# A change to a kernel

A Trainium2 kernel in raw Bass. Each change is traced through the code before it is run; then its result is given, and at the end why.

## The inputs

From the reference program:

~~~python
kernel_name = 'mk_lm_tower_d1_tok_ids1024_r4_aff61f'
~~~

The reference program's inputs, by name, type and shape:

~~~text
x: int32 [4, 1024]
L0_tok_weights: float32 [1026, 256]
L0_attn_w_attn: float32 [768, 256]
L0_attn_w_proj: float32 [256, 256]
L0_ffn_w1: float32 [1024, 256]
L0_ffn_b1: float32 [1024]
L0_ffn_w2: float32 [256, 1024]
L0_ffn_b2: float32 [256]
~~~

## The kernel

This version passes the check below. Parts that the changes do not touch are left out, as marked.

~~~python
from contextlib import ExitStack
import concourse.bass as bass
from concourse import mybir
ALU = mybir.AluOpType
ACT = mybir.ActivationFunctionType
AX = mybir.AxisListType
BF16 = mybir.dt.bfloat16
F32 = mybir.dt.float32
I32 = mybir.dt.int32
U32 = mybir.dt.uint32
P = 128
PAD_IDX = 1.0
SEP_ID = 4.0
HEADS = 16
SLOT = 32
RG = P // SLOT
LN_EPS = 1e-5
QMAX = 127.0
MIN_RANGE = 1e-6
MIN_MEAN = 1e-8
ROUND = 12582912.0
MASKED = -1e30
NO_CAP = 1e9
def lm_tower_kernel(nc, tokens, table, w_attn, w_proj, w1, b1, w2, b2, out):
    B, T = tokens.shape
    C = table.shape[1]
    D = C // HEADS
    DV = D + 1
    HID = w1.shape[0]
    NT = T // P
    KC = C // P
    HC = HID // P
    G4 = HEADS // RG
    HALF = P // 4 // 2
    RLAST = P - SLOT
    TAIL = T - P
    assert (P, KC, G4, RG, B) == (128, 2, 4, 4, 4)
    with ExitStack() as ctx:
        def sb(name, shape, dt):
            return ctx.enter_context(nc.sbuf_tensor(name, shape, dt))
        def sem(name):
            return ctx.enter_context(nc.semaphore(name))
        h = sb("h", [P, B, NT, C], F32)
        zqT = sb("zqT", [P, KC, B * T], BF16)
        w1T = sb("w1T", [P, KC, HID], BF16)
        w2T = sb("w2T", [P, HC, C], BF16)
        gq = sb("gq", [P, 2, HC, 512], BF16)
        identf = sb("identf", [P, P], F32)
        identb = sb("identb", [P, P], BF16)
        ones3 = sb("ones3", [SLOT, P], BF16)
        b1T = sb("b1T", [P, HC], F32)
        b1s = sb("b1s", [P, HC], F32)
        b2p = sb("b2p", [SLOT, C], BF16)
        sc = sb("sc", [P, 32], F32)
        gm = sb("gm", [P, B * HC], F32)
        gbuf = sb("gbuf", [P, B, HC, T], F32)
        arena = gbuf[:, :, :, :].rearrange("p b c t -> p (b c t)")
        z = arena[:, (B - 1) * HC * T:].rearrange("p (b t c) -> p b t c", b=B, t=NT)
        side = sb("side", [P, T + 384], F32)
        gqf = gq[:, :, :, :].rearrange("p i c n -> p (i c n)").bitcast(F32)
        zqf = zqT[:, :, :].rearrange("p k n -> p (k n)").bitcast(F32)
        areas = {"arena": arena[:, :(B - 1) * HC * T], "z": arena[:, (B - 1) * HC * T:], "side": side[:, :],
                 "gq": gqf, "zqT": zqf}
        top = {n: 0 for n in areas}
        def carve(words, dt=F32, area="arena"):
            a = areas[area][:, top[area]:top[area] + words]
            top[area] += words
            assert top[area] <= areas[area].shape[1], area
            return a if dt == F32 else a.bitcast(dt)
# ... lines 70 to 76 left out
        w2q = carve(KC * HID // 2, BF16).rearrange("p (o c) -> p o c", c=HID)
        wqkT = carve(KC * 2 * HEADS * SLOT).rearrange("p (k s n) -> p k s n", k=KC, s=2)
        wvT = carve(KC * C).rearrange("p (k n) -> p k n", k=KC)
        wpT = carve(KC * C).rearrange("p (k n) -> p k n", k=KC)
        w1row = carve(C)
        iota = carve(T, area="side")
        zq = gqf.bitcast(BF16).rearrange("p (b n) -> p b n", b=B)
        xf, notpad, valid, sepj = (carve(T, area="zqT")[0:B, :] for _ in range(4))
        xs, lastsep, pos = sepj.bitcast(I32), notpad, xf
        bat = carve(8)[0:B, :]
        idx = carve(B * NT, U32)
        nbi = carve(8, I32)
        xh = carve(B * C).rearrange("p (b c) -> p b c", b=B)
# ... lines 90 to 92 left out
        prob = carve(2 * HEADS * P).rearrange("p (i r g k) -> p i r g k", i=2, r=RG, g=G4)
# ... lines 94 to 109 left out
        gtab = carve(C, area="gq")
        mcount = carve(TAIL, area="gq")
        den = carve(TAIL, area="gq")
        rtab = carve(TAIL, area="gq")
        stats = carve(B * NT * 6, area="side").rearrange("p (n s) -> p n s", s=6)
        mv = carve(B * NT * 2, area="side").rearrange("p (n s) -> p n s", s=2)
        rstd = carve(B * NT)
        zm = carve(NT)
        b2f = carve(C, area="gq")[0:3, :]
        b2r = carve(C, area="gq")[0:3, :]
        b2h = carve(3 * C // 2, BF16, area="gq")[0:3, :].rearrange("p (i c) -> p i c", i=3)
        b2s = carve(2 * C)[0:3, :].rearrange("p (i c) -> p i c", i=2)
        ones = carve(P)
        wsum = carve(4)
# ... lines 124 to 137 left out
        ps = ctx.enter_context(nc.psum_tensor("ps", [P, 8, 512], F32))
        ATT_SC, ATT_INV, EXP_SC, OUT_SC = 0, 2, 4, 5
        W_MAX, W_ALL, W_SC, W_INV = 6, 8, 10, 12
        Z_MAX, Z_ALL, Z_SC, Z_INV, S1 = 14, 15, 16, 17, 18
        G_MAX, G_ALL, G_SC, G_INV, S2 = 19, 20, 21, 22, 23
        RMAGIC, MARK = 24, 25
        def col(i, n=1):
            return sc[:, i:i + n]
        s_x, s_wa, s_wp, s_row, s_w1, s_w2, s_b1, s_b2, s_fill = [
            sem(n) for n in ("s_x", "s_wa", "s_wp", "s_row", "s_w1", "s_w2", "s_b1", "s_b2", "s_fill")]
# ... lines 148 to 150 left out
        s_dch = sem("s_dch")
# ... lines 152 to 188 left out
        s_h2 = sem("s_h2")
        s_rows = sem("s_rows")
        s_cols = sem("s_cols")
        s_bd = sem("s_bd")
        s_G = sem("s_G")
        s_Gev = sem("s_Gev")
        s_R = sem("s_R")
        s_tail = sem("s_tail")
        s_ht = sem("s_ht")
        s_mv = sem("s_mv")
        s_rstd = sem("s_rstd")
        s_zmax = sem("s_zmax")
        s_zall = sem("s_zall")
        s_s1 = sem("s_s1")
        s_zr = sem("s_zr")
        s_zq = sem("s_zq")
        s_zT = sem("s_zT")
        s_zTev = sem("s_zTev")
        s_h1 = sem("s_h1")
        s_gelu = sem("s_gelu")
        s_gred = sem("s_gred")
        s_gmax = sem("s_gmax")
        s_gall = sem("s_gall")
        s_s2 = sem("s_s2")
        s_gr = sem("s_gr")
        s_gq = sem("s_gq")
        s_o = sem("s_o")
        s_fin = sem("s_fin")
        s_out = sem("s_out")
# ... lines 218 to 226 left out
        def standing_wait(eng, s, value):
            eng.compute_val(value)
            eng.wait_ge(s_nb, 1)
            eng.wait_ge(s, value)
        def later_tiles(eng, begin, tile):
            eng.wait_ge(s_nb, 1)
            most = eng.value_load(nbi[0:1, B:B + 1], min_val=1, max_val=NT)
            with eng.If(most > 1):
                tiles, count = eng.alloc_register("tiles"), eng.alloc_register("count")
                eng.reg_mov(tiles, 0)
                eng.reg_mov(count, 0)
                begin()
                with eng.Fori(0, B) as b:
                    active = eng.value_load(nbi[0:1, bass.ds(b, 1)], min_val=1, max_val=NT)
                    with eng.Fori(1, NT) as t:
                        with eng.If(active > t):
                            n = eng.snap(tiles, min_val=0, max_val=B * NT)
                            tile(b, t, n, count)
                            eng.reg_add(tiles, tiles, 1)
                        eng.nop()
                    eng.nop()
                eng.nop()
        def key_blocks(eng, t, count, unit):
            with eng.Fori(0, t) as kb:
                unit(kb, eng.snap(count, min_val=0, max_val=B * NT * NT), False)
                eng.reg_add(count, count, 1)
            unit(t, eng.snap(count, min_val=0, max_val=B * NT * NT), True)
            eng.reg_add(count, count, 1)
        block = ctx.enter_context(nc.Block())
        @block.sync
        def _(sp):
            sp.dma_start(xs, tokens).then_inc(s_x, 16)
            sp.dma_start(b1r, b1.rearrange("(c p) -> c p", p=P)).then_inc(s_b1, 16)
            sp.dma_start(wa, w_attn.rearrange("(o p) c -> p o c", p=P)).then_inc(s_wa, 16)
            sp.dma_start(wp, w_proj.rearrange("(o p) c -> p o c", p=P)).then_inc(s_wp, 16)
            sp.dma_start(w1row, table[1:2, :].broadcast_to([P, C])).then_inc(s_row, 16)
            sp.dma_start(w1f.rearrange("p (o c) -> p o c", c=C),
                         w1.rearrange("(o p) c -> p o c", p=P)).then_inc(s_w1, 16)
            sp.dma_start(w2f.rearrange("p (o c) -> p o c", c=HID),
                         w2.rearrange("(o p) c -> p o c", p=P)).then_inc(s_w2, 16)
            sp.dma_start(b2f, b2.rearrange("(a c) -> a c", a=1).broadcast_to([3, C])).then_inc(s_b2, 16)
            sp.wait_ge(s_row, 16)
            for b in range(B):
                sp.dma_start(h[:, b, 1:, :], w1row.unsqueeze(1).broadcast_to([P, NT - 1, C])).then_inc(s_fill, 16)
            for n in range(2 * B):
                sp.wait_ge(s_fin, n + 1)
                b, t0 = n // 2, NT // 2 * (n % 2)
                sp.dma_start(out[b, t0 * P:(t0 + NT // 2) * P, :].rearrange("(t p) c -> p t c", p=P),
                             h[:, b, t0:t0 + NT // 2, :]).then_inc(s_out, 16)
            sp.wait_ge(s_out, 16 * 2 * B)
        @block.gpsimd
        def _(pool):
            chain = [0]
            def link(ins):
                chain[0] += 1
                ins.then_inc(s_pch, 1)
                pool.wait_ge(s_pch, chain[0])
            g = nc.gpsimd
            g.iota(iota, [[1, T]], base=0, channel_multiplier=0,
                   allow_small_or_imprecise_dtypes=True).then_inc(s_iota, 1)
            link(g.memset(identf[:, :], 0.0))
            g.affine_select(identf[:, :], identf[:, :], [[-1, P]], ALU.not_equal, 1.0, base=0,
                            channel_multiplier=1).then_inc(s_const, 1)
            pool.wait_ge(s_const, 1)
            g.tensor_copy(identb[:, :], identf[:, :]).then_inc(s_const, 1)
            g.memset(ones, 1.0).then_inc(s_const, 1)
            g.memset(wqkT.rearrange("p k s n -> p (k s n)"), 0.0).then_inc(s_const, 1)
# ... lines 294 to 301 left out
            link(g.memset(halves, -0.5))
            pool.wait_ge(s_idx, 1)
            for b in range(B):
                g.indirect_dma_start(h[:, b, 0, :], None, table,
# ... lines 306 to 321 left out
            g.tensor_tensor(rstd[:, 0:B], rstd[:, 0:B], halves[:, 0:B], ALU.pow).then_inc(s_rstd1, 1)
            pool.wait_ge(s_wmax, 1)
            g.partition_all_reduce(col(W_ALL, 2), col(W_MAX, 2), P, bass.bass_isa.ReduceOp.max).then_inc(s_wsc, 1)
            pool.wait_ge(s_wsc, 2)
            pool.wait_ge(s_w1, 16)
            link(g.tensor_scalar(w1f, w1f, col(W_INV), ROUND, ALU.mult, ALU.add))
            g.tensor_scalar(w1q.rearrange("p o c -> p (o c)"), w1f, -ROUND, 1.0, ALU.add,
                            ALU.mult).then_inc(s_w1q, 1)
            pool.wait_ge(s_w2, 16)
            link(g.tensor_scalar(w2f, w2f, col(W_INV + 1), ROUND, ALU.mult, ALU.add))
            g.tensor_scalar(w2q.rearrange("p o c -> p (o c)"), w2f, -ROUND, 1.0, ALU.add,
                            ALU.mult).then_inc(s_w2q, 1)
            def begin():
                pool.wait_ge(s_job, 4)
                pool.wait_ge(s_w1q, 1)
                pool.wait_ge(s_w2q, 1)
                g.memset(vals.rearrange("p t n -> p (t n)"), 1.0).then_inc(s_Bones, 1)
            def tile(b, t, n, count):
                standing_wait(pool, s_Bh, n + 1)
                g.tensor_copy(idxblk, idx[:, bass.ds(t * B + b, 1)]).then_inc(s_Bidx, 1)
                standing_wait(pool, s_Bidx, n + 1)
                g.indirect_dma_start(hblk, None, table,
                                     bass.IndirectOffsetOnAxis(ap=idxblk, axis=0)).then_inc(s_Bemb, 16)
                standing_wait(pool, s_Bmv, n + 1)
                g.tensor_scalar(brstd, bmv[:, 1:2], LN_EPS, None, ALU.add).then_inc(s_Bvar, 1)
                standing_wait(pool, s_Bvar, n + 1)
                g.tensor_tensor(brstd, brstd, halves[:, 0:1], ALU.pow).then_inc(s_Brstd, 1)
            later_tiles(pool, begin, tile)
            for t in range(NT):
                pool.wait_ge(s_mv, t + 1)
                link(g.tensor_scalar(rstd[:, B * t:B * t + B], mv[:, B * t:B * t + B, 1], LN_EPS, None, ALU.add))
                g.tensor_tensor(rstd[:, B * t:B * t + B], rstd[:, B * t:B * t + B], halves[:, 0:B],
                                ALU.pow).then_inc(s_rstd, 1)
            pool.wait_ge(s_zmax, 1)
            g.partition_all_reduce(col(Z_ALL), col(Z_MAX), P, bass.bass_isa.ReduceOp.max).then_inc(s_zall, 1)
            pool.wait_ge(s_gmax, 1)
            g.partition_all_reduce(col(G_ALL), col(G_MAX), P, bass.bass_isa.ReduceOp.max).then_inc(s_gall, 1)
        @block.scalar
        def _(act):
            a = nc.scalar
            def job(n, dst):
                act.wait_ge(s_job, n + 1)
                src = ps[:, 6 + n % 2, :].bitcast(BF16)[:, 0:512]
                if dst is wqkT:
                    src = src.rearrange("p (k h d) -> p k h d", k=KC, h=HEADS)
                    dst = wqkT[:, :, n, :].rearrange("p k (h s) -> p k h s", h=HEADS)[:, :, :, 0:D]
                else:
                    src = src.rearrange("p (k n) -> p k n", k=KC)
                a.copy(dst, src).then_inc(s_jobev, 1)
            act.wait_ge(s_const, 5)
            for n in range(2):
                job(n, wqkT)
            job(2, wvT)
            job(3, wpT)
            act.wait_ge(s_xhT, 1)
            a.copy(xhT, ps[:, 0:2, :]).then_inc(s_xhTev, 1)
            for i in range(2):
                act.wait_ge(s_v, i + 1)
                a.copy(vx[:, 2 * i:2 * i + 2, :, 0:D].rearrange("p b h d -> p (b h) d"),
                       ps[:, i, :].rearrange("p (n d) -> p n d", d=D)).then_inc(s_vev, 1)
            for n in range(1, 2 * G4, 2):
                act.wait_ge(s_qk, n + 1)
                a.copy(qkT[:, n // G4, n % G4, :], ps[:, 2 + n % 4, :]).then_inc(s_qkeva, 1)
            for b in range(B):
                act.wait_ge(s_sub, b + 1)
# ... lines 387 to 395 left out
            def tile(b, t, n, count):
                standing_wait(act, s_BxT, n + 1)
                a.copy(xblkT, ps[:, 0, 0:KC * P].rearrange("p (k n) -> p k n", k=KC)).then_inc(s_BxTe, 1)
                standing_wait(act, s_Bqkv, n + 1)
                a.copy(keys[:, 0, :].rearrange("p (g n) -> p g n", g=G4),
                       qkT[:, 1, :, bass.ds(b * P, P)]).then_inc(s_Bkv, 1)
                a.copy(vals[:, 0, :], vx[:, bass.ds(b, 1)].rearrange("p b h d -> p (b h d)")).then_inc(s_Bkv, 1)
                a.copy(qblk, ps[:, 3, :]).then_inc(s_Bkv, 1)
                a.copy(keys[:, bass.ds(t, 1), :].rearrange("p t n -> p (t n)"), ps[:, 2, :]).then_inc(s_Bkv, 1)
                a.copy(vals[:, bass.ds(t, 1), :].rearrange("p t (h d) -> p (t h) d", d=DV)[:, :, 0:D],
                       ps[:, 1, 0:C].rearrange("p (h d) -> p h d", d=D)).then_inc(s_Bkv, 1)
                standing_wait(act, s_Bkv, n * 5 + 5)
                def unit(kb, u, diagonal):
                    standing_wait(act, s_BO, u + 1)
                    a.copy(kblk, keys[:, bass.ds(kb, 1), :].rearrange("p t n -> p (t n)")).then_inc(s_Bst, 1)
                    a.copy(vblk, vals[:, bass.ds(kb, 1), :].rearrange("p t n -> p (t n)")).then_inc(s_Bst, 1)
                    standing_wait(act, s_Bsub, u + 1)
                    pb = prob[:, 0].rearrange("p r g k -> p (r g k)")
                    a.activation(pb, pb, ACT.Exp, scale=col(EXP_SC)).then_inc(s_Bexp, 1)
                    a.activation(alpha, alpha, ACT.Exp, scale=col(EXP_SC)).then_inc(s_Bexp, 1)
                key_blocks(act, t, count, unit)
                standing_wait(act, s_ByT, n + 1)
                a.copy(yblkT, ps[:, 1, 0:KC * P].rearrange("p (k n) -> p k n", k=KC)).then_inc(s_ByTe, 1)
            later_tiles(act, lambda: act.wait_ge(s_Bones, 1), tile)
            for i in range(4):
                job(4 + i, w1T[:, :, 256 * i:256 * i + 256])
            for i in range(4):
                job(8 + i, w2T[:, 2 * i:2 * i + 2, :])
            act.wait_ge(s_G, 1)
            a.copy(gtab, ps[:, 6, 0:C]).then_inc(s_Gev, 1)
            act.wait_ge(s_s1, 2)
            with act.Fori(0, B) as b:
                for c in range(HC):
                    act.wait_ge(s_h1, b * HC + (c + 1))
                    a.activation(gbuf[:, bass.ds(b, 1), c, :].rearrange("p b (u n) -> p (b u) n", u=2),
                                 ps[:, 2 * (c % 2):2 * (c % 2) + 2, :], ACT.Gelu,
                                 bias=b1s[:, c:c + 1], scale=col(S1)).then_inc(s_gelu, 1)
            act.wait_ge(s_s2, 1)
            with act.Fori(0, B) as b:
                for u in range(2):
                    gv = gbuf[:, bass.ds(b, 1), :, 512 * u:512 * u + 512].rearrange("p b c n -> p (b c) n")
                    a.activation(gv, gv, ACT.Identity, bias=col(RMAGIC), scale=col(G_INV)).then_inc(s_gr, 1)
        @block.vector
        def _(dve):
            v = nc.vector
            chain = [0]
            def link(ins):
                chain[0] += 1
                ins.then_inc(s_dch, 1)
                dve.wait_ge(s_dch, chain[0])
            def nextwait(ins):
                chain[0] += 1
                ins.then_inc(s_dch, 1)
                return chain[0]
            nextwait(v.memset(col(RMAGIC), ROUND))
            dve.wait_ge(s_x, 16)
            link(v.tensor_copy(xf, xs))
            dve.wait_ge(s_iota, 1)
            link(v.tensor_scalar(notpad, xf, PAD_IDX, None, ALU.not_equal))
            nextwait(v.tensor_tensor_scan(valid, notpad, notpad, 1.0, ALU.mult, ALU.mult))
            link(v.scalar_tensor_tensor(sepj, xf, SEP_ID, iota[0:B, :], ALU.is_equal, ALU.mult))
            link(v.tensor_tensor_scan(lastsep, sepj, sepj, 0.0, ALU.max, ALU.max))
            link(v.scalar_tensor_tensor(pos, iota[0:B, :], 1.0, lastsep, ALU.add, ALU.subtract))
            nextwait(v.tensor_tensor(pos, pos, valid, ALU.mult))
            link(v.tensor_reduce(bat[:, 0:1], valid, AX.X, ALU.add))
            link(v.tensor_scalar(bat[:, 1:2], bat[:, 0:1], 1.0 / P, -(P - 1.0) / (2 * P), ALU.mult, ALU.add))
# ... lines 462 to 513 left out
            def scores(b):
                dve.wait_ge(s_S, b + 1)
                link(v.tensor_reduce(smax[:, b], ps[:, 0:4, :].rearrange("p r (g k) -> p r g k", g=G4), AX.X,
                                     ALU.max))
                if b >= 2:
                    dve.wait_ge(s_T, RG * (b - 1))
                v.tensor_tensor(prob[:, b % 2].rearrange("p r g k -> p (r g) k"),
                                ps[:, 0:4, :].rearrange("p r (g k) -> p (r g) k", g=G4),
                                smax[:, b].rearrange("p r g -> p (r g)").unsqueeze(2).broadcast_to([P, HEADS, P]),
                                ALU.subtract).then_inc(s_sub, 1)
            def turned(b):
                for r in range(1, RG, 2):
                    dve.wait_ge(s_T, RG * b + r + 1)
                    v.tensor_copy(probT[:, r].rearrange("p g q -> p (g q)"), ps[:, 4 + r % 2, :]).then_inc(s_Tevd, 1)
# ... lines 528 to 564 left out
            def heads(x):
                return x.rearrange("p (g r d) -> p r g d", g=G4, r=RG)
            def tile(b, t, n, count):
                def done(ins):
                    ins.then_inc(s_Bd, 1)
                    dve.reg_add(dreg, dreg, 1)
                    standing_wait(dve, s_Bd, dve.snap(dreg, min_val=1, max_val=1 << 20))
# ... lines 572 to 626 left out
            def begin():
                dve.reg_mov(dreg, 0)
                dve.sem_inc(s_BOe, 1)
# ... lines 630 to 639 left out
            v.scalar_tensor_tensor(b2p[0:3, :], b2h[:, 2], identf[0:3, 2:3], b2s[:, 1], ALU.mult,
                                   ALU.add).then_inc(s_b2p, 1)
            dve.wait_ge(s_cols, 1)
            dve.wait_ge(s_poolc, 7)
# ... lines 644 to 647 left out
            dve.wait_ge(s_cols, 2)
            link(v.tensor_copy(decol, ps[:, 5, 0:2]))
            link(v.tensor_scalar(mcount, iota[:, P:T], jcol, 0.0, ALU.subtract, ALU.max))
            link(v.tensor_scalar(den, mcount, decol[:, 1:2], decol[:, 0:1], ALU.mult, ALU.add))
            link(v.reciprocal(den, den))
            v.scalar_tensor_tensor(rtab, mcount, cap, den, ALU.min, ALU.mult).then_inc(s_R, 1)
            dve.wait_ge(s_fill, 16 * B)
            def stat(t):
                for b in range(B):
                    nextwait(v.bn_stats(stats[:, B * t + b, :], h[:, b, t, :]))
                dve.wait_ge(s_dch, chain[0])
                for b in range(B):
                    ins = v.bn_aggr(mv[:, B * t + b, :], stats[:, B * t + b, :])
                    if b < B - 1:
                        nextwait(ins)
                ins.then_inc(s_mv, 1)
            def norm(t):
                dve.wait_ge(s_rstd, t + 1)
                for b in range(B):
                    n = nextwait(v.tensor_scalar(z[:, b, t, :], h[:, b, t, :], mv[:, B * t + b, 0:1],
                                                 rstd[:, B * t + b:B * t + b + 1], ALU.subtract, ALU.mult))
                dve.wait_ge(s_dch, n)
                nextwait(v.tensor_reduce(zm[:, t:t + 1], z[:, :, t, :], AX.XY, ALU.max, apply_absolute_value=True))
            dve.wait_ge(s_h2, B)
            stat(0)
            for t in range(1, NT):
                dve.wait_ge(s_tail, t)
                v.scalar_tensor_tensor(h[:, :, t, :], ps[:, 4 * (t % 2):4 * (t % 2) + 4, 0:C], col(OUT_SC),
                                       h[:, :, t, :], ALU.mult, ALU.add).then_inc(s_ht, 1)
                dve.wait_ge(s_ht, t)
                stat(t)
                norm(t - 1)
            norm(NT - 1)
            dve.wait_ge(s_dch, chain[0])
            v.tensor_reduce(col(Z_MAX), zm, AX.X, ALU.max).then_inc(s_zmax, 1)
            dve.wait_ge(s_zall, 1)
            link(v.tensor_scalar(col(Z_SC), col(Z_ALL), MIN_RANGE, 1.0 / QMAX, ALU.max, ALU.mult))
            link(v.reciprocal(col(Z_INV), col(Z_SC)))
            v.tensor_tensor(col(S1), col(Z_SC), col(W_SC), ALU.mult).then_inc(s_s1, 1)
            dve.wait_ge(s_s1, 1)
            v.tensor_scalar(b1s[:, :], b1T[:, :], col(S1), None, ALU.mult).then_inc(s_s1, 1)
            def zquant(b):
                zv = z[:, b].rearrange("p t c -> p (t c)")
                v.tensor_scalar(zv, zv, col(Z_INV), ROUND, ALU.mult, ALU.add).then_inc(s_zr, 1)
                dve.wait_ge(s_zr, b + 1)
                v.tensor_scalar(zq[:, b, :], zv, ROUND, None, ALU.subtract).then_inc(s_zq, 1)
            def zturned(b):
                for k in range(KC):
                    dve.wait_ge(s_zT, KC * b + k + 1)
                    v.tensor_copy(zqT[:, k, T * b:T * b + T], ps[:, 4 + k, :].bitcast(BF16)).then_inc(s_zTev, 1)
            zquant(0)
            for b in range(B):
                if b + 1 < B:
                    zquant(b + 1)
                zturned(b)
            with dve.Fori(0, B) as b:
                for c in range(HC):
                    dve.wait_ge(s_gelu, b * HC + (c + 1))
                    v.tensor_reduce(gm[:, bass.ds(b * HC + c, 1)],
                                    gbuf[:, bass.ds(b, 1), c, :].rearrange("p b n -> p (b n)"), AX.X, ALU.max,
                                    apply_absolute_value=True).then_inc(s_gred, 1)
            dve.wait_ge(s_gred, B * HC)
            v.tensor_reduce(col(G_MAX), gm[:, :], AX.X, ALU.max).then_inc(s_gmax, 1)
            dve.wait_ge(s_gall, 1)
            link(v.tensor_scalar(col(G_SC), col(G_ALL), MIN_RANGE, 1.0 / QMAX, ALU.max, ALU.mult))
            link(v.tensor_tensor(col(S2), col(G_SC), col(W_SC + 1), ALU.mult))
            v.reciprocal(col(G_INV), col(G_SC)).then_inc(s_s2, 1)
            def final(n, b, u):
                dve.wait_ge(s_o, n + 1)
                hv = h[:, bass.ds(b, 1), 4 * u:4 * u + 4, :].rearrange("p b (k t) c -> p (b k) (t c)", k=2)
                v.scalar_tensor_tensor(hv, ps[:, 4 * u:4 * u + 2, :], col(S2), hv, ALU.mult,
                                       ALU.add).then_inc(s_fin, 1)
            def ints(n, b, u, first):
                dve.wait_ge(s_gr, n + 1)
                if not first:
                    dve.wait_ge(s_o, n - 1)
                v.tensor_scalar(gq[:, u], gbuf[:, bass.ds(b, 1), :, 512 * u:512 * u + 512]
                                .rearrange("p b c n -> p (b c) n"), ROUND, None, ALU.subtract).then_inc(s_gq, 1)
            ints(0, 0, 0, True)
            ints(1, 0, 1, True)
            final(0, 0, 0)
            with dve.Fori(1, B) as b:
                ints(b * 2, b, 0, False)
                final(b * 2 - 1, b - 1, 1)
                ints(b * 2 + 1, b, 1, False)
                final(b * 2, b, 0)
            final(2 * B - 1, B - 1, 1)
        @block.tensor
        def _(pe):
            m = nc.tensor
            def job(n, srcs):
                if n >= 2:
                    pe.wait_ge(s_jobev, n - 1)
                bank = ps[:, 6 + n % 2, :].bitcast(BF16)
                for i, s in enumerate(srcs):
                    last = m.transpose(bank[:, P * i:P * i + P], s, identb[:, :])
                last.then_inc(s_job, 1)
# ... lines 745 to 750 left out
            m.transpose(ps[:, 4, 256:256 + HC], b1r, identf[0:HC, 0:HC])
            m.matmul(ps[0:1, 4, 128:128 + B], bat[:, 2:3], identf[0:B, 0:B], start=True, stop=True).then_inc(s_posT, 1)
            pe.wait_ge(s_wsum, 1)
            m.matmul(ps[:, 5, 0:2], ones, wsum[:, 0:2], start=True, stop=True).then_inc(s_wtot, 1)
            pe.wait_ge(s_wq, 1)
            for s in range(3):
# ... lines 757 to 801 left out
            def turn(b):
                pe.wait_ge(s_exp, b + 1)
                for r in range(RG):
                    n = RG * b + r
                    if n >= 2:
                        if n % 2:
                            pe.wait_ge(s_Tevd, (n - 2) // 2 + 1)
                        else:
                            pe.wait_ge(s_Teva, (n - 2) // 2 + 1)
                    for g in range(G4):
                        last = m.transpose(ps[:, 4 + r % 2, P * g:P * g + P], prob[:, b % 2, r, g, :], identf[:, :])
                    last.then_inc(s_T, 1)
# ... lines 814 to 923 left out
                                    bd[:, b, k].rearrange("p i h -> p (i h)"), wpT[:, k, :],
                                    start=(k == 0), stop=(k == KC - 1))
            last.then_inc(s_G, 1)
            pe.wait_ge(s_Gev, 1)
            pe.wait_ge(s_R, 1)
            pe.wait_ge(s_h2, B)
            for t in range(1, NT):
                if t >= 3:
                    pe.wait_ge(s_ht, t - 2)
                for b in range(B):
                    q = slice(SLOT * b, SLOT * b + SLOT)
                    last = m.matmul(ps[:, 4 * (t % 2) + b, 0:C], rtab[q, P * (t - 1):P * t], gtab[q, :],
                                    start=True, stop=True)
                last.then_inc(s_tail, 1)
            def zturn(b):
                pe.wait_ge(s_zq, b + 1)
                if b:
                    pe.wait_ge(s_zTev, KC * b)
                for k in range(KC):
                    for t in range(NT):
                        last = m.transpose(ps[:, 4 + k, :].bitcast(BF16)[:, P * t:P * t + P],
                                           zq[:, b, C * t + P * k:C * t + P * k + P], identb[:, :])
                    last.then_inc(s_zT, 1)
            def hidden(b, first):
                pe.wait_ge(s_zTev, KC * b + KC)
                for c in range(HC):
                    if not first or c >= 2:
                        pe.wait_ge(s_gelu, b * HC + (c - 1))
                    for k in range(KC):
                        for u in range(2):
                            last = m.matmul(ps[:, 2 * (c % 2) + u, :], w1T[:, k, P * c:P * c + P],
                                            zqT[:, k, bass.ds(b * T + 512 * u, 512)],
                                            start=(k == 0), stop=(k == KC - 1))
                    last.then_inc(s_h1, 1)
            pe.wait_ge(s_ht, NT - 1)
            zturn(0)
            for b in range(B):
                if b + 1 < B:
                    zturn(b + 1)
                hidden(b, b == 0)
            pe.wait_ge(s_b2p, 1)
            def second(n, u, first):
                pe.wait_ge(s_gq, n + 1)
                if not first:
                    pe.wait_ge(s_fin, n - 1)
                for i in range(4):
                    o = ps[:, 4 * u + i // 2, C * (i % 2):C * (i % 2) + C]
                    for c in range(HC):
                        m.matmul(o, gq[:, u, c, P * i:P * i + P], w2T[:, c, :], start=(c == 0), stop=False)
                    last = m.matmul(o, ones3[0:3, :], b2p[0:3, :], start=False, stop=True)
                last.then_inc(s_o, 1)
            pe.wait_ge(s_gelu, B * HC)
            second(0, 0, True)
            second(1, 1, True)
            with pe.Fori(1, B) as b:
                second(b * 2, 0, False)
                second(b * 2 + 1, 1, False)
_INS = ["x", "L0_tok_weights", "L0_attn_w_attn", "L0_attn_w_proj", "L0_ffn_w1", "L0_ffn_b1", "L0_ffn_w2",
        "L0_ffn_b2"]
def kernel(**inputs):
    import numpy as _np
    import concourse.bacc as _bacc
    from concourse import mybir as _mybir
    from concourse.bass_utils import run_bass_kernel_spmd as _run
    nc = _bacc.Bacc("TRN2", target_bir_lowering=False, num_devices=1)
    arrays, args = {}, []
    for name in _INS:
        a = _np.ascontiguousarray(inputs[name])
        arrays[f"in_{name}_dram"] = a
        args.append(nc.dram_tensor(f"in_{name}_dram", a.shape, _mybir.dt.from_np(a.dtype), kind="ExternalInput").ap())
    shape = (*inputs["x"].shape, inputs["L0_tok_weights"].shape[1])
    args.append(nc.dram_tensor("out_0_dram", shape, _mybir.dt.float32, kind="ExternalOutput").ap())
    lm_tower_kernel(nc, *args)
    r = _run(nc, [arrays], core_ids=[0])
    return r.results[0]["out_0_dram"]
~~~

## The check

Each version is built for the chip and then run in the instruction-level simulator with its race detector on. The run must end, and the outputs must be finite and agree with the reference within bounds. A version can fail by a data race, a semaphore race, a deadlock, NaN or inf, wrong values, a read of memory that it has not written, or a refusal by the build. The simulator fills memory that was never written with NaN and refuses most reads of bytes that still belong to an earlier tile. The race detector takes semaphore waits and drains, with what follows from them, as order. Queue order serves between TensorE's matmuls and transposes, except in the row-tile case below; on another engine it does not order a compute instruction's write after an earlier compute instruction's read, whatever the distance. It also counts as data races, when nothing orders them, two engines on one PSUM bank and 32-partition quadrant, reads included; two matmuls from different row tiles of one tiling mode into one bank and quadrant; and two Pool instructions in which different Q7 cores both read or both write the same 16 partitions, the cores being counted from each operand's start partition. A wait on an engine's compute instruction covers its earlier compute instructions. Most reads of SBUF or PSUM bytes last written under another tensor's name are refused, padding included.

## Change 1, to the kernel above

~~~diff
--- before.py
+++ after.py
@@ -34,6 +34,8 @@
     HALF = P // 4 // 2
     RLAST = P - SLOT
     TAIL = T - P
+    GT = 256
+    NG = T // GT
     assert (P, KC, G4, RG, B) == (128, 2, 4, 4, 4)
     with ExitStack() as ctx:
         def sb(name, shape, dt):
@@ -44,7 +46,7 @@
         zqT = sb("zqT", [P, KC, B * T], BF16)
         w1T = sb("w1T", [P, KC, HID], BF16)
         w2T = sb("w2T", [P, HC, C], BF16)
-        gq = sb("gq", [P, 2, HC, 512], BF16)
+        gq = sb("gq", [P, NG, HC, GT], BF16)
         identf = sb("identf", [P, P], F32)
         identb = sb("identb", [P, P], BF16)
         ones3 = sb("ones3", [SLOT, P], BF16)
@@ -55,7 +57,7 @@
         gm = sb("gm", [P, B * HC], F32)
         gbuf = sb("gbuf", [P, B, HC, T], F32)
         arena = gbuf[:, :, :, :].rearrange("p b c t -> p (b c t)")
-        z = arena[:, (B - 1) * HC * T:].rearrange("p (b t c) -> p b t c", b=B, t=NT)
+        zf = arena[:, (B - 1) * HC * T:].rearrange("p (k n) -> p k n", k=KC)
         side = sb("side", [P, T + 384], F32)
         gqf = gq[:, :, :, :].rearrange("p i c n -> p (i c n)").bitcast(F32)
         zqf = zqT[:, :, :].rearrange("p k n -> p (k n)").bitcast(F32)
@@ -80,7 +82,6 @@
         wpT = carve(KC * C).rearrange("p (k n) -> p k n", k=KC)
         w1row = carve(C)
         iota = carve(T, area="side")
-        zq = gqf.bitcast(BF16).rearrange("p (b n) -> p b n", b=B)
         xf, notpad, valid, sepj = (carve(T, area="zqT")[0:B, :] for _ in range(4))
         xs, lastsep, pos = sepj.bitcast(I32), notpad, xf
         bat = carve(8)[0:B, :]
@@ -114,6 +115,9 @@
         stats = carve(B * NT * 6, area="side").rearrange("p (n s) -> p n s", s=6)
         mv = carve(B * NT * 2, area="side").rearrange("p (n s) -> p n s", s=2)
         rstd = carve(B * NT)
+        nbias = carve(B * NT)
+        z, added = (prob[:, n].rearrange("p r g k -> p (r g k)").rearrange("p (i b c) -> p i b c", i=2, b=B)
+                    for n in range(2))
         zm = carve(NT)
         b2f = carve(C, area="gq")[0:3, :]
         b2r = carve(C, area="gq")[0:3, :]
@@ -194,16 +198,20 @@
         s_Gev = sem("s_Gev")
         s_R = sem("s_R")
         s_tail = sem("s_tail")
+        s_added = sem("s_added")
         s_ht = sem("s_ht")
         s_mv = sem("s_mv")
         s_rstd = sem("s_rstd")
         s_zmax = sem("s_zmax")
         s_zall = sem("s_zall")
         s_s1 = sem("s_s1")
+        s_nbias = sem("s_nbias")
+        s_z = sem("s_z")
+        s_zT = sem("s_zT")
+        s_zf = sem("s_zf")
         s_zr = sem("s_zr")
+        s_zq0 = sem("s_zq0")
         s_zq = sem("s_zq")
-        s_zT = sem("s_zT")
-        s_zTev = sem("s_zTev")
         s_h1 = sem("s_h1")
         s_gelu = sem("s_gelu")
         s_gred = sem("s_gred")
@@ -268,12 +276,12 @@
             sp.wait_ge(s_row, 16)
             for b in range(B):
                 sp.dma_start(h[:, b, 1:, :], w1row.unsqueeze(1).broadcast_to([P, NT - 1, C])).then_inc(s_fill, 16)
-            for n in range(2 * B):
+            for n in range(B * NG):
                 sp.wait_ge(s_fin, n + 1)
-                b, t0 = n // 2, NT // 2 * (n % 2)
-                sp.dma_start(out[b, t0 * P:(t0 + NT // 2) * P, :].rearrange("(t p) c -> p t c", p=P),
-                             h[:, b, t0:t0 + NT // 2, :]).then_inc(s_out, 16)
-            sp.wait_ge(s_out, 16 * 2 * B)
+                b, t0 = n // NG, GT // P * (n % NG)
+                sp.dma_start(out[b, t0 * P:t0 * P + GT, :].rearrange("(t p) c -> p t c", p=P),
+                             h[:, b, t0:t0 + GT // P, :]).then_inc(s_out, 16)
+            sp.wait_ge(s_out, 16 * B * NG)
         @block.gpsimd
         def _(pool):
             chain = [0]
@@ -347,13 +355,27 @@
                 standing_wait(pool, s_Bvar, n + 1)
                 g.tensor_tensor(brstd, brstd, halves[:, 0:1], ALU.pow).then_inc(s_Brstd, 1)
             later_tiles(pool, begin, tile)
-            for t in range(NT):
+            def deviation(t):
                 pool.wait_ge(s_mv, t + 1)
                 link(g.tensor_scalar(rstd[:, B * t:B * t + B], mv[:, B * t:B * t + B, 1], LN_EPS, None, ALU.add))
                 g.tensor_tensor(rstd[:, B * t:B * t + B], rstd[:, B * t:B * t + B], halves[:, 0:B],
                                 ALU.pow).then_inc(s_rstd, 1)
+            deviation(0)
+            pool.wait_ge(s_fill, 16 * B)
+            for t in range(1, NT):
+                pool.wait_ge(s_added, t)
+                g.tensor_tensor(h[:, :, t, :], h[:, :, t, :], added[:, t % 2], ALU.add).then_inc(s_ht, 1)
+                if t > 1:
+                    deviation(t - 1)
+            deviation(NT - 1)
             pool.wait_ge(s_zmax, 1)
             g.partition_all_reduce(col(Z_ALL), col(Z_MAX), P, bass.bass_isa.ReduceOp.max).then_inc(s_zall, 1)
+            pool.wait_ge(s_s1, 1)
+            for b in range(1, B):
+                link(g.tensor_scalar(zf[:, :, T * b:T * b + T], zf[:, :, T * b:T * b + T], col(Z_INV), ROUND,
+                                     ALU.mult, ALU.add))
+                g.tensor_scalar(zqT[:, :, T * b:T * b + T], zf[:, :, T * b:T * b + T], -ROUND, 1.0, ALU.add,
+                                ALU.mult).then_inc(s_zq, 1)
             pool.wait_ge(s_gmax, 1)
             g.partition_all_reduce(col(G_ALL), col(G_MAX), P, bass.bass_isa.ReduceOp.max).then_inc(s_gall, 1)
         @block.scalar
@@ -422,18 +444,50 @@
             for i in range(4):
                 job(8 + i, w2T[:, 2 * i:2 * i + 2, :])
             act.wait_ge(s_G, 1)
-            a.copy(gtab, ps[:, 6, 0:C]).then_inc(s_Gev, 1)
+            a.activation(gtab, ps[:, 6, 0:C], ACT.Identity, scale=col(OUT_SC)).then_inc(s_Gev, 1)
+            def normalise(t):
+                act.wait_ge(s_nbias, t + 1)
+                if t >= 2:
+                    act.wait_ge(s_zT, t - 1)
+                for b in range(B):
+                    n = B * t + b
+                    a.activation(z[:, t % 2, b, :], h[:, b, t, :], ACT.Identity, bias=nbias[:, n:n + 1],
+                                 scale=rstd[:, n:n + 1]).then_inc(s_z, 1)
+            def turned(t):
+                act.wait_ge(s_zT, t + 1)
+                a.copy(zf.rearrange("p k (b t n) -> p t (k b) n", b=B, t=NT)[:, t],
+                       ps[:, 4 + 2 * (t % 2):6 + 2 * (t % 2), :].rearrange("p k (b n) -> p (k b) n",
+                                                                           b=B)).then_inc(s_zf, 1)
+            def fetch(t):
+                act.wait_ge(s_tail, t)
+                if t >= 3:
+                    act.wait_ge(s_ht, t - 2)
+                a.copy(added[:, t % 2].rearrange("p b c -> p (b c)"),
+                       ps[:, 2 * (t % 2):2 * (t % 2) + 2, :].rearrange("p k n -> p (k n)")).then_inc(s_added, 1)
+            fetch(1)
+            fetch(2)
+            for t in range(NT):
+                normalise(t)
+                if t + 3 < NT:
+                    fetch(t + 3)
+                if t:
+                    turned(t - 1)
+            turned(NT - 1)
+            act.wait_ge(s_s1, 1)
+            for u in range(2):
+                zv = zf[:, :, 512 * u:512 * u + 512]
+                a.activation(zv, zv, ACT.Identity, bias=col(RMAGIC), scale=col(Z_INV)).then_inc(s_zr, 1)
             act.wait_ge(s_s1, 2)
-            with act.Fori(0, B) as b:
-                for c in range(HC):
-                    act.wait_ge(s_h1, b * HC + (c + 1))
-                    a.activation(gbuf[:, bass.ds(b, 1), c, :].rearrange("p b (u n) -> p (b u) n", u=2),
-                                 ps[:, 2 * (c % 2):2 * (c % 2) + 2, :], ACT.Gelu,
-                                 bias=b1s[:, c:c + 1], scale=col(S1)).then_inc(s_gelu, 1)
+            for n in range(B * HC):
+                b, c = n // HC, n % HC
+                act.wait_ge(s_h1, n + 1)
+                a.activation(gbuf[:, b, c, :].rearrange("p (u n) -> p u n", u=2),
+                             ps[:, 2 * (n % 4):2 * (n % 4) + 2, :], ACT.Gelu,
+                             bias=b1s[:, c:c + 1], scale=col(S1)).then_inc(s_gelu, 1)
             act.wait_ge(s_s2, 1)
             with act.Fori(0, B) as b:
-                for u in range(2):
-                    gv = gbuf[:, bass.ds(b, 1), :, 512 * u:512 * u + 512].rearrange("p b c n -> p (b c) n")
+                for i in range(NG):
+                    gv = gbuf[:, bass.ds(b, 1), :, GT * i:GT * i + GT].rearrange("p b c n -> p (b c) n")
                     a.activation(gv, gv, ACT.Identity, bias=col(RMAGIC), scale=col(G_INV)).then_inc(s_gr, 1)
         @block.vector
         def _(dve):
@@ -651,7 +705,6 @@
             link(v.tensor_scalar(den, mcount, decol[:, 1:2], decol[:, 0:1], ALU.mult, ALU.add))
             link(v.reciprocal(den, den))
             v.scalar_tensor_tensor(rtab, mcount, cap, den, ALU.min, ALU.mult).then_inc(s_R, 1)
-            dve.wait_ge(s_fill, 16 * B)
             def stat(t):
                 for b in range(B):
                     nextwait(v.bn_stats(stats[:, B * t + b, :], h[:, b, t, :]))
@@ -661,23 +714,26 @@
                     if b < B - 1:
                         nextwait(ins)
                 ins.then_inc(s_mv, 1)
-            def norm(t):
+            def bias(t):
                 dve.wait_ge(s_rstd, t + 1)
-                for b in range(B):
-                    n = nextwait(v.tensor_scalar(z[:, b, t, :], h[:, b, t, :], mv[:, B * t + b, 0:1],
-                                                 rstd[:, B * t + b:B * t + b + 1], ALU.subtract, ALU.mult))
-                dve.wait_ge(s_dch, n)
-                nextwait(v.tensor_reduce(zm[:, t:t + 1], z[:, :, t, :], AX.XY, ALU.max, apply_absolute_value=True))
+                dve.wait_ge(s_mv, t + 1)
+                v.scalar_tensor_tensor(nbias[:, B * t:B * t + B], mv[:, B * t:B * t + B, 0], -1.0,
+                                       rstd[:, B * t:B * t + B], ALU.mult, ALU.mult).then_inc(s_nbias, 1)
+            def largest(t):
+                dve.wait_ge(s_zf, t + 1)
+                nextwait(v.tensor_reduce(zm[:, t:t + 1], zf.rearrange("p k (b t n) -> p t (k b) n", b=B, t=NT)[:, t],
+                                         AX.XY, ALU.max, apply_absolute_value=True))
             dve.wait_ge(s_h2, B)
             stat(0)
             for t in range(1, NT):
-                dve.wait_ge(s_tail, t)
-                v.scalar_tensor_tensor(h[:, :, t, :], ps[:, 4 * (t % 2):4 * (t % 2) + 4, 0:C], col(OUT_SC),
-                                       h[:, :, t, :], ALU.mult, ALU.add).then_inc(s_ht, 1)
                 dve.wait_ge(s_ht, t)
                 stat(t)
-                norm(t - 1)
-            norm(NT - 1)
+                bias(t - 1)
+                if t >= 3:
+                    largest(t - 3)
+            bias(NT - 1)
+            for t in range(NT - 3, NT):
+                largest(t)
             dve.wait_ge(s_dch, chain[0])
             v.tensor_reduce(col(Z_MAX), zm, AX.X, ALU.max).then_inc(s_zmax, 1)
             dve.wait_ge(s_zall, 1)
@@ -686,20 +742,10 @@
             v.tensor_tensor(col(S1), col(Z_SC), col(W_SC), ALU.mult).then_inc(s_s1, 1)
             dve.wait_ge(s_s1, 1)
             v.tensor_scalar(b1s[:, :], b1T[:, :], col(S1), None, ALU.mult).then_inc(s_s1, 1)
-            def zquant(b):
-                zv = z[:, b].rearrange("p t c -> p (t c)")
-                v.tensor_scalar(zv, zv, col(Z_INV), ROUND, ALU.mult, ALU.add).then_inc(s_zr, 1)
-                dve.wait_ge(s_zr, b + 1)
-                v.tensor_scalar(zq[:, b, :], zv, ROUND, None, ALU.subtract).then_inc(s_zq, 1)
-            def zturned(b):
-                for k in range(KC):
-                    dve.wait_ge(s_zT, KC * b + k + 1)
-                    v.tensor_copy(zqT[:, k, T * b:T * b + T], ps[:, 4 + k, :].bitcast(BF16)).then_inc(s_zTev, 1)
-            zquant(0)
-            for b in range(B):
-                if b + 1 < B:
-                    zquant(b + 1)
-                zturned(b)
+            for u in range(2):
+                dve.wait_ge(s_zr, u + 1)
+                v.tensor_scalar(zqT[:, :, 512 * u:512 * u + 512], zf[:, :, 512 * u:512 * u + 512], ROUND, None,
+                                ALU.subtract).then_inc(s_zq0, 1)
             with dve.Fori(0, B) as b:
                 for c in range(HC):
                     dve.wait_ge(s_gelu, b * HC + (c + 1))
@@ -712,26 +758,29 @@
             link(v.tensor_scalar(col(G_SC), col(G_ALL), MIN_RANGE, 1.0 / QMAX, ALU.max, ALU.mult))
             link(v.tensor_tensor(col(S2), col(G_SC), col(W_SC + 1), ALU.mult))
             v.reciprocal(col(G_INV), col(G_SC)).then_inc(s_s2, 1)
-            def final(n, b, u):
+            def final(n, b, i):
                 dve.wait_ge(s_o, n + 1)
-                hv = h[:, bass.ds(b, 1), 4 * u:4 * u + 4, :].rearrange("p b (k t) c -> p (b k) (t c)", k=2)
-                v.scalar_tensor_tensor(hv, ps[:, 4 * u:4 * u + 2, :], col(S2), hv, ALU.mult,
-                                       ALU.add).then_inc(s_fin, 1)
-            def ints(n, b, u, first):
+                hv = h[:, bass.ds(b, 1), 2 * i:2 * i + 2, :].rearrange("p b t c -> p (b t c)")
+                v.scalar_tensor_tensor(hv, ps[:, i, :], col(S2), hv, ALU.mult, ALU.add).then_inc(s_fin, 1)
+            def ints(n, b, i, first):
                 dve.wait_ge(s_gr, n + 1)
                 if not first:
-                    dve.wait_ge(s_o, n - 1)
-                v.tensor_scalar(gq[:, u], gbuf[:, bass.ds(b, 1), :, 512 * u:512 * u + 512]
+                    dve.wait_ge(s_o, n - (NG - 1))
+                v.tensor_scalar(gq[:, i], gbuf[:, bass.ds(b, 1), :, GT * i:GT * i + GT]
                                 .rearrange("p b c n -> p (b c) n"), ROUND, None, ALU.subtract).then_inc(s_gq, 1)
-            ints(0, 0, 0, True)
-            ints(1, 0, 1, True)
-            final(0, 0, 0)
+            for i in range(NG):
+                ints(i, 0, i, True)
+                if i >= 2:
+                    final(i - 2, 0, i - 2)
             with dve.Fori(1, B) as b:
-                ints(b * 2, b, 0, False)
-                final(b * 2 - 1, b - 1, 1)
-                ints(b * 2 + 1, b, 1, False)
-                final(b * 2, b, 0)
-            final(2 * B - 1, B - 1, 1)
+                for i in range(NG):
+                    ints(b * NG + i, b, i, False)
+                    if i < 2:
+                        final(b * NG + i - 2, b - 1, NG + i - 2)
+                    else:
+                        final(b * NG + i - 2, b, i - 2)
+            for i in range(NG - 2, NG):
+                final((B - 1) * NG + i, B - 1, i)
         @block.tensor
         def _(pe):
             m = nc.tensor
@@ -927,57 +976,62 @@
             pe.wait_ge(s_Gev, 1)
             pe.wait_ge(s_R, 1)
             pe.wait_ge(s_h2, B)
-            for t in range(1, NT):
+            def later(t):
                 if t >= 3:
-                    pe.wait_ge(s_ht, t - 2)
+                    pe.wait_ge(s_added, t - 2)
                 for b in range(B):
                     q = slice(SLOT * b, SLOT * b + SLOT)
-                    last = m.matmul(ps[:, 4 * (t % 2) + b, 0:C], rtab[q, P * (t - 1):P * t], gtab[q, :],
-                                    start=True, stop=True)
+                    last = m.matmul(ps[:, 2 * (t % 2) + b // 2, C * (b % 2):C * (b % 2) + C],
+                                    rtab[q, P * (t - 1):P * t], gtab[q, :], start=True, stop=True)
                 last.then_inc(s_tail, 1)
-            def zturn(b):
-                pe.wait_ge(s_zq, b + 1)
-                if b:
-                    pe.wait_ge(s_zTev, KC * b)
-                for k in range(KC):
-                    for t in range(NT):
-                        last = m.transpose(ps[:, 4 + k, :].bitcast(BF16)[:, P * t:P * t + P],
-                                           zq[:, b, C * t + P * k:C * t + P * k + P], identb[:, :])
-                    last.then_inc(s_zT, 1)
-            def hidden(b, first):
-                pe.wait_ge(s_zTev, KC * b + KC)
+            def zturn(t):
+                pe.wait_ge(s_z, B * t + B)
+                if t >= 2:
+                    pe.wait_ge(s_zf, t - 1)
+                for k in range(KC):
+                    for b in range(B):
+                        last = m.transpose(ps[:, 4 + 2 * (t % 2) + k, P * b:P * b + P],
+                                           z[:, t % 2, b, P * k:P * k + P], identf[:, :])
+                last.then_inc(s_zT, 1)
+            for t in range(1, NT):
+                later(t)
+                if t >= 2:
+                    zturn(t - 2)
+            zturn(NT - 2)
+            zturn(NT - 1)
+            def hidden(b, c, first):
+                if not first:
+                    pe.wait_ge(s_gelu, b * HC + (c - 3))
+                for k in range(KC):
+                    for u in range(2):
+                        last = m.matmul(ps[:, 2 * (c % 4) + u, :], w1T[:, k, P * c:P * c + P],
+                                        zqT[:, k, bass.ds(b * T + 512 * u, 512)],
+                                        start=(k == 0), stop=(k == KC - 1))
+                last.then_inc(s_h1, 1)
+            pe.wait_ge(s_zq0, 2)
+            for c in range(HC):
+                hidden(0, c, c < 4)
+            with pe.Fori(1, B) as b:
+                pe.wait_ge(s_zq, b)
                 for c in range(HC):
-                    if not first or c >= 2:
-                        pe.wait_ge(s_gelu, b * HC + (c - 1))
-                    for k in range(KC):
-                        for u in range(2):
-                            last = m.matmul(ps[:, 2 * (c % 2) + u, :], w1T[:, k, P * c:P * c + P],
-                                            zqT[:, k, bass.ds(b * T + 512 * u, 512)],
-                                            start=(k == 0), stop=(k == KC - 1))
-                    last.then_inc(s_h1, 1)
-            pe.wait_ge(s_ht, NT - 1)
-            zturn(0)
-            for b in range(B):
-                if b + 1 < B:
-                    zturn(b + 1)
-                hidden(b, b == 0)
+                    hidden(b, c, False)
             pe.wait_ge(s_b2p, 1)
-            def second(n, u, first):
+            def second(n, i, first):
                 pe.wait_ge(s_gq, n + 1)
                 if not first:
-                    pe.wait_ge(s_fin, n - 1)
-                for i in range(4):
-                    o = ps[:, 4 * u + i // 2, C * (i % 2):C * (i % 2) + C]
+                    pe.wait_ge(s_fin, n - (NG - 1))
+                for j in range(GT // P):
+                    o = ps[:, i, C * j:C * j + C]
                     for c in range(HC):
-                        m.matmul(o, gq[:, u, c, P * i:P * i + P], w2T[:, c, :], start=(c == 0), stop=False)
+                        m.matmul(o, gq[:, i, c, P * j:P * j + P], w2T[:, c, :], start=(c == 0), stop=False)
                     last = m.matmul(o, ones3[0:3, :], b2p[0:3, :], start=False, stop=True)
                 last.then_inc(s_o, 1)
             pe.wait_ge(s_gelu, B * HC)
-            second(0, 0, True)
-            second(1, 1, True)
+            for i in range(NG):
+                second(i, i, True)
             with pe.Fori(1, B) as b:
-                second(b * 2, 0, False)
-                second(b * 2 + 1, 1, False)
+                for i in range(NG):
+                    second(b * NG + i, i, False)
 _INS = ["x", "L0_tok_weights", "L0_attn_w_attn", "L0_attn_w_proj", "L0_ffn_w1", "L0_ffn_b1", "L0_ffn_w2",
         "L0_ffn_b2"]
 def kernel(**inputs):
~~~

### Trace

1. Hunks in the diff's order.
- GT=256 and NG=4. gq becomes [P,4,8,256], the same bytes. z over gbuf's last quarter becomes zf [P,2,4096], and the zq view goes.
- nbias is carved (32 words). z and added become views of prob's two halves.
- New semaphores are s_added, s_nbias, s_z, s_zf and s_zq0; s_zTev goes.
- SP stores 16 pieces of 256 rows.
- Pool does the h addition for later tiles, and the quantisation of batches 1 to 3.
- ACT scales gtab by OUT_SC, copies the later tiles out of PSUM, normalises, evacuates transposes, rounds batch 0, and runs gelu over four bank pairs.
- DVE computes nbias, maxima over zf, and batch 0's zqT. The final stage uses one bank per 256 rows.
- PE: later(t) now packs four batches into two banks. zturn transposes fp32 z, hidden uses four bank pairs, and second uses banks 0 to 3.

2. Shapes. With HEADS=16, T=1024, C=256 and HC=8, prob holds 2*16*128 = 4096 words. Each half is 2048 = 2*4*256, which matches "(i b c)". zf is HC*T = 8192 = 2*4096 words, so it fits. The 32 words of growth are small.

3. Can the new pipeline deadlock?
- PE runs later(1), later(2), zturn(0), later(3), zturn(1), and so on. ACT runs fetch(1), fetch(2), normalise(0), fetch(3), normalise(1), fetch(4), turned(0).
- normalise(0) needs s_nbias 1. DVE gives it after stat(1), which needs s_ht 1, which Pool gives after s_added 1 from fetch(1).
- zturn(0) then has s_z 4. later(3) needs s_added 1, and fetch(3) needs s_tail 3 and s_ht 1.
- Middle trip: fetch(5) needs s_tail 5, so zturn(2) must pass first. It needs s_z 12 from normalise(2), which precedes fetch(5), and s_zf 1 from turned(0), which also precedes it.
- DVE at t=3 does bias(2) before largest(0), so normalise(2) does not depend on that maximum.
- End: bias(7) needs s_rstd 8 from deviation(7), which follows s_mv 8. Nothing cycles.

4. Do the z and added buffers turn over safely? normalise(2) rewrites z[0] after "act.wait_ge(s_zT, t - 1)" = 1, so zturn(0) has read it. fetch(3) rewrites added[1] after s_ht 1, so Pool has read it. Both close on those waits.

5. h: the fill by DMA is now followed by Pool's `pool.wait_ge(s_fill, 16 * B)`. DVE reads h[:, :, t] after s_ht t and ACT after s_nbias, so the removed DVE wait is covered transitively. The Pool addition has SBUF operands only, which is legal.

6. PSUM banks of later(t). For t=1, 2*(t%2) = 2:
 - b=0: q = 0..31, bank 2, columns 0..255;
 - b=1: q = 32..63, bank 2, columns 256..511;
 - b=2: q = 64..95, bank 3, columns 0..255;
 - b=3: q = 96..127, bank 3, columns 256..511.
The operands are "rtab[q, P * (t - 1):P * t], gtab[q, :]", so K=32, and the start partition in SBUF chooses the row tile: 0, 32, 64, 96. The output covers 128 partitions, hence all four quadrants.

7. Does anything order b=0 and b=1? The loop body has only m.matmul. The single increment, "last.then_inc(s_tail, 1)", follows all four, and no wait stands between. Queue order on TensorE does not serve across row tiles of one tiling mode in one bank and quadrant. The Trainium skill's PSUM page states that different row tiles cannot access one bank at the same time and that software must synchronise them. It measured error 1004 for two such writes in one bank and quadrant at four or more columns, and here there are 256. Disjoint columns do not help, since the conflict is by bank and quadrant.

8. Was this so before? The old output was "ps[:, 4 * (t % 2) + b, 0:C]": banks 4..7 for t=1 and 0..3 for t=2, one bank per row tile. The packing "2 * (t % 2) + b // 2" with "C * (b % 2)" is what brings two row tiles into one bank. At t=2, banks 0 and 1 are shared likewise, and at t=7 banks 2 and 3 again. The pair occurs on every trip, whatever the data.

9. Does `start=True` on b=1 harm b=0's values? It clears bits, not data, and each group is one matmul. Values would stay right apart from the collision.

10. Transposes: zturn(0) writes banks 4 and 5, and zturn(1) banks 6 and 7. The operands span 128 partitions, so there is one full row tile. `pe.wait_ge(s_zf, t - 1)` guards reuse. DVE's read of bank 5 (decol) precedes s_R, and ACT's read of bank 6 precedes s_Gev. These close.

11. Hidden and gelu: c uses banks 2*(c%4) and the next one. The wait s_gelu >= b*8+c-3 covers the chunk four earlier; for b=1, c=0 it is 5, chunk 4 of batch 0 in a different pair is covered, and chunk 4 is n=4 with count 5, the pair of c=0. That is exact. For b=3, gelu overwrites zf after s_h1, which follows "pe.wait_ge(s_zq, b)" = 3, when Pool has finished reading zf.

12. Second and final: group n reuses bank i after s_fin >= n-3, which is group n-4 finished. ints waits s_o >= n-3 likewise. SP stores rows 256*i, matching h tiles 2i and 2i+1. These close.

13. Weighing: deadlock, buffer reuse and counts close. Uses of banks 0 to 3 before later(1) lie partly in lines left out and are not judged. The certain fault is step 7: at t=1 two matmuls from row tiles 0 and 32 write bank 2, all quadrants, unordered. The build has no rule against it, so the forecast is that the race detector reports a PSUM data race at that stage.

Verdict before the run: it fails with a data race (chance of passing: 4 in 100).

### Result

The version failed with a data race.

~~~text
PsumBankConflict: PSUM bank conflict (core 0): PE WRITE(ps) and the earlier PE WRITE(ps) both use PSUM bank 2, partitions 0-31, and nothing orders them: the earlier instruction is PE instruction #343 and engine PE is only synchronized with PE instructions through #342. PSUM collision: two Tensor Engine matmuls from different row tiles (stationary operands at SBUF partitions 0 and 32, tiling mode 32x128) write the same PSUM bank quadrant (partitions 0-127 and 0-127) without ordering. The PE array runs different row tiles of one tiling mode concurrently; on trn2 this is NRT error 1004 (PSUM_COLLISION) at 4 or more fp32 columns per matmul and silently wrong sums at 1-2 columns.
Prior Instruction I-2405 :  PE Matmult wait:S[s_h2]>=4 out=[dt.float32@ps_set+1024:[[4096, 128], [1, 256]]] in=[dt.float32@gq_set:[[4096, 32], [1, 256]], dt.float32@gq_set+2048:[[4096, 32], [1, 128]]] start_tensor_calc=True stop_tensor_calc=True tile_size=(32, 128) tile_position=(0, 0) 
Current Instruction I-2406 :  PE Matmult out=[dt.float32@ps_set+1280:[[4096, 128], [1, 256]]] in=[dt.float32@gq_set+131072:[[4096, 32], [1, 256]], dt.float32@gq_set+133120:[[4096, 32], [1, 128]]] start_tensor_calc=True stop_tensor_calc=True tile_size=(32, 128) tile_position=(32, 0) 
~~~

## Trying a fix

Step 7 found it: PE instruction #343 and the next, row tiles 0 and 32, are the b=0 and b=1 matmuls of `later(1)`, unordered in bank 2. A repair needs one bank per row tile; banks 0 to 3 suffice, single-buffered, leaving `zturn` banks 4 to 7.

~~~diff
--- before.py
+++ after.py
@@ -463,6 +463,5 @@
                 if t >= 3:
                     act.wait_ge(s_ht, t - 2)
-                a.copy(added[:, t % 2].rearrange("p b c -> p (b c)"),
-                       ps[:, 2 * (t % 2):2 * (t % 2) + 2, :].rearrange("p k n -> p (k n)")).then_inc(s_added, 1)
+                a.copy(added[:, t % 2], ps[:, 0:B, 0:C]).then_inc(s_added, 1)
             fetch(1)
             fetch(2)
@@ -978,9 +977,9 @@
             pe.wait_ge(s_h2, B)
             def later(t):
-                if t >= 3:
-                    pe.wait_ge(s_added, t - 2)
+                if t >= 2:
+                    pe.wait_ge(s_added, t - 1)
                 for b in range(B):
                     q = slice(SLOT * b, SLOT * b + SLOT)
-                    last = m.matmul(ps[:, 2 * (t % 2) + b // 2, C * (b % 2):C * (b % 2) + C],
+                    last = m.matmul(ps[:, b, 0:C],
                                     rtab[q, P * (t - 1):P * t], gtab[q, :], start=True, stop=True)
                 last.then_inc(s_tail, 1)
~~~

Each row tile gets its own bank, and `later(t)` waits until `fetch(t - 1)` has read all four. That fetch needs only `s_tail` t-1 and, from t=4, `s_ht` t-3. It stands before `normalise(t - 3)` on ACT, ahead of what the next `zturn` needs, so no cycle forms. Transposes keep banks 4 to 7. The remaining risk is a second fault in the new z, zf or Pool stages, resting partly on left-out lines. Chance of passing: 80 in 100.

The patched version passed the check.

The run confirms in the simulator, not on a chip, that one bank per row tile with the tightened wait clears the race. The patch cures the fault. It gives up double buffering of the later tiles in PSUM. "A repair needs one bank per row tile" is false: waits between bank-sharing matmuls in `later` would also serve. "That fetch needs only" omits ACT's queue: from t=4 it also follows `normalise(t - 4)`. The hunks were not tested separately.

## Why change 1 failed

The rule that decides the case is in the Trainium skill's PSUM page: software must order writes of different row tiles to one bank. The check states that queue order does not serve there. Before the change, the bank index `4 * (t % 2) + b` kept the row tiles of a trip apart. A chip would be harmed too: the page reports an error for such writes at this width (not run here).

The trace in hindsight. Steps 6 and 7 decided it, and step 8 names the protection lost. Step 11 has false words: "chunk 4 of batch 0 in a different pair" is wrong, since 4 % 4 = 0 is the pair of c=0, as the same sentence then says; the count of 5 is right. The patched version keeps the z and added buffers, transposes, gelu banks and final stage and passed, so the pass bears out, for the simulator, that the stages in steps 4, 5, 10, 11 and 12 are ordered. Step 3's order was run with the tighter `s_added` wait and did not deadlock. Step 13 left uses before `later(1)` to omitted lines, and the pass covers them for the simulator only on the paths that the run executed.

To carry over. When matmul outputs are packed closer in PSUM, read the start partition of each stationary operand: matmuls that fill only part of the array's rows, as with K=32 here, are in different row tiles when they start at different ones. If they are of one tiling mode and their outputs share a bank and a 32-partition quadrant, something must keep them apart, such as separate banks, a wait or an explicit drain, however disjoint their columns.
